# A change to a kernel

A Trainium2 kernel in raw Bass. Each change is traced through the code before it is run; then its result is given, and at the end why.

## The inputs

From the reference program:

~~~python
kernel_name = 'mk_flamingo_gated_d2_seqx_r8_b63ef2'
~~~

The reference program's inputs, by name, type and shape:

~~~text
x: float32 [8, 256, 256]
ctx_2048: float32 [8, 64, 256]
g_xattn: float32 [2]
g_ffn: float32 [2]
L0_xattn_Wq: float32 [256, 256]
L0_xattn_Wg: float32 [256, 256]
L0_xattn_bg: float32 [256]
L0_xattn_Wkv: float32 [512, 256]
L0_xattn_Wo: float32 [256, 256]
L0_ffn_router_w: float32 [8, 256]
L0_ffn_w_gate: float32 [8, 256, 176]
L0_ffn_w_up: float32 [8, 256, 176]
L0_ffn_w_down: float32 [8, 176, 256]
L0_ffn_sw_gate: float32 [256, 704]
L0_ffn_sw_up: float32 [256, 704]
L0_ffn_sw_down: float32 [704, 256]
L0_ffn_shared_gate_w: float32 [256]
L1_xattn_Wq: float32 [256, 256]
L1_xattn_bq: float32 [256]
L1_xattn_Wkv: float32 [256, 512]
L1_xattn_bkv: float32 [512]
L1_xattn_Wp: float32 [256, 256]
L1_xattn_bp: float32 [256]
L1_ffn_router_w: float32 [16, 256]
L1_ffn_gate_w: float32 [16, 176, 256]
L1_ffn_up_w: float32 [16, 176, 256]
L1_ffn_down_w: float32 [16, 256, 176]
L1_ffn_shared_gate_w: float32 [704, 256]
L1_ffn_shared_up_w: float32 [704, 256]
L1_ffn_shared_down_w: float32 [256, 704]
L1_ffn_se_gate_w: float32 [1, 256]
~~~

## The kernel

This version passes the check below. Parts that the changes do not touch are left out, as marked.

~~~python
import math
from contextlib import ExitStack
import concourse.bass as bass
from concourse import mybir
F32 = mybir.dt.float32
F16 = mybir.dt.float16
I16 = mybir.dt.int16
I32 = mybir.dt.int32
U32 = mybir.dt.uint32
ACT = mybir.ActivationFunctionType
ALU = mybir.AluOpType
AX = mybir.AxisListType.X
P = 128
D = 256
# ... lines 15 to 26 left out
def gated_flamingo(nc, a, out):
# ... lines 28 to 50 left out
    with ExitStack() as ctx:
# ... lines 52 to 55 left out
        PS = ctx.enter_context(nc.psum_tensor("PS", [P, 8, 512], F32))
# ... lines 57 to 165 left out
        def at_least(eng, s, base, n):
            if isinstance(base, int) and base + n <= 0:
                return
            assert isinstance(base, int) or n > 0, "a wait on a register's value has to be positive"
            if isinstance(s, Count):
                s, n = s.sem, n + s.start
            if isinstance(base, int):
                if base + n > 0:
                    eng.wait_ge(s, base + n)
            else:
                eng.wait_ge(s, base + n)
# ... lines 177 to 813 left out
                at_least(dve, s_hh[l], 0, s - 1)
                up = PS[0:r, 2 * u + 1, :] if k < SFULL else PS[SREM:2 * SREM, 2 * u, :]
                nc.vector.scalar_tensor_tensor(wk1[0:r, 2 + u, :], up, 1 / SW, wk1[0:r, u, :],
                                               ALU.mult, ALU.mult).then_inc(s_h[l].sem, 1)
            def shared_low(s):
                u, r = s % 2, (P if s % KSH < SFULL else SREM)
                at_least(dve, s_hh[l], 0, s + 1)
                at_least(dve, s_d[l], 0, s + 1 - HR)
                low = wkh[:, HR + s % HR, :] if r == P else wkh[SREM:2 * SREM, s % HR, :]
                nc.vector.tensor_tensor(low, wk1[0:r, 2 + u, :], wkh[0:r, s % HR, :],
                                        ALU.subtract).then_inc(s_hl[l].sem, 1)
            for s in range(max(HALF + 3, FIRST_STEPS[l])):
                if s == HALF + 2:
                    shared_out(0)
                route_part_dve(dve, l, s)
                if s < HALF:
                    shared_product(s)
                if 1 <= s < HALF + 1:
                    shared_low(s - 1)
            def low_x(base, s):
                at_least(dve, e_xh[l], base, s + 1)
                nc.vector.tensor_tensor(wkh[:, 2 * (s % 2) + 1, :], PS[:, 4 + s % 2, :], wkh[:, 2 * (s % 2), :],
                                        ALU.subtract).then_inc(e_xl[l].sem, 1)
                j = slice(2 * (base + s), 2 * (base + s) + 2) if isinstance(base, int) else bass.ds(base * 2 + 2 * s, 2)
                v = s % 2
                nc.vector.tensor_tensor(wtmp[v][:, :, 0:n_], xg[l][s % XR[l]][:, :, D:D + n_], expert_of[l][:, j, :], ALU.mult)
                dve.drain()
                nc.vector.tensor_reduce(wv[v], wtmp[v][:, :, 0:n_], AX, ALU.add)
                dve.drain()
            def group(base, s):
                u = s % 2
                if inside(base, s, 0, NG[l] - 1):
                    low_x(base, s + 1)
                if inside(base, s, 0, NG[l]):
                    at_least(dve, e_silu[l], base, s + 1)
                    for n in range(2):
                        last = nc.vector.scalar_tensor_tensor(wk1[:, 2 + u, n * EI:(n + 1) * EI], PS[:, 2 * u + n, EI:EG],
                                                              wv[u][:, n:n + 1], wk1[:, u, n * EI:(n + 1) * EI],
                                                              ALU.mult, ALU.mult)
                    last.then_inc(e_h[l].sem, 1)
                if inside(base, s, 1, NG[l] + 1):
                    at_least(dve, e_hh[l], base, s)
                    nc.vector.tensor_tensor(wkh[:, 7 - 2 * u, 0:2 * P], PS[:, 6, 0:2 * P], wkh[:, 6 - 2 * u, 0:2 * P],
                                            ALU.subtract)
                    nc.vector.tensor_tensor(wkh[LOW_AT:LOW_AT + EREM, 6 - 2 * u, 2 * P:4 * P], PS[0:EREM, 6, 2 * P:4 * P],
                                            wkh[0:EREM, 6 - 2 * u, 2 * P:4 * P], ALU.subtract).then_inc(e_hl[l].sem, 1)
                if inside(base, s, 2, NG[l] + 2):
                    at_least(dve, e_d[l], base, s - 1)
                    at_least(dve, e_st[l][u], base * 8, 16 * ((s - 2) // 2))
                    nc.vector.tensor_copy(yb[u], PS[:, 7, :]).then_inc(e_y[l].sem, 1)
            nc.vector.memset(wkh[LOW_AT - 32:LOW_AT, 4::2, 2 * P:4 * P], 0.0)
            dve.drain()
            low_x(0, 0)
            steps(dve, NG[l] + 2, XR[l], XR[l], 3, group)
            for s in range(HALF, NSH + 3):
                i = s - HALF
                if i >= KSH + 2 and (s - 2) % KSH == 0:
                    shared_out((s - 2) // KSH - 1)
                if s < NSH:
                    shared_product(s)
                if l == 0:
                    ahead_dve(dve, i)
                if HALF + 1 <= s < NSH + 1:
                    shared_low(s - 1)
                if l == 0 and 1 <= i < 1 + NT - LATE:
                    combine(i - 1)
                if l == 1 and i <= LAST_PAIRS:
                    combine_pairs(i)
                if l == 0 and i in STATS_STEPS:
                    b = STATS_STEPS.index(i)
                    stats(*range(4 * b, 4 * b + 4))
                    if b == 0:
                        stats_end(0, EARLY)
            return combine
        p_v = sem("p_v"); p_vq = sem("p_vq"); p_vT = sem("p_vT"); p_sv = sem("p_sv"); p_wh = sem("p_wh")
        p_k = sem("p_k"); p_kq = sem("p_kq"); p_kT = sem("p_kT"); p_kd = sem("p_kd"); p_kpad = sem("p_kpad"); p_kf = sem("p_kf"); p_ks = sem("p_ks")
        q_xn = sem("q_xn"); q_xT = sem("q_xT"); q_xh = sem("q_xh"); q_xl = sem("q_xl"); q_ps = sem("q_ps")
        q_frac = sem("q_frac"); q_int = sem("q_int"); q_T = sem("q_T"); q_ready = sem("q_ready")
        h_qk = sem("h_qk"); h_max = sem("h_max"); h_exp = sem("h_exp")
        h_pT = [sem(f"h_pT{u}") for u in range(4)]; h_pv = sem("h_pv")
# ... lines 894 to 900 stand in the diff
                eng.wait_ge(h_pT[n % 4], 16 * (n // 4 + 1))
        GROUPS = NT // 2
        GSTEPS = 2 * PAIRS
        q_row = q_t = xn32[:, 0:2 * D]
        q_hl = xn32[:, 4 * D:6 * D].bitcast(F16).rearrange("p (h n) -> p h n", h=2)
        small = slotv
        q_ic = xn32[:, 8 * D:16 * D].bitcast(F16).rearrange("p (t n) -> p t n", t=2)[:, :, 0:4 * D]
        q_i = q_ic.rearrange("p t (h i d) -> p t h i d", i=4, d=HD)
        o_n = [xn32[:, 2 * D:4 * D], wk1[:, 3, :]]
        q_s = small[:, 2:4, :]
        o_sum = [small[:, 6 + u] for u in range(2)]
        h_nb = [small[:, 10 + u, 0:2] for u in range(3)]
        h_any = [wk1[:, u // 2, u % 2 * (CTX // 2):(u % 2 + 1) * (CTX // 2)].bitcast(F16) for u in range(6)]
        q_iT = [w.bitcast(F16).rearrange("p (g n) -> p g n", n=P) for w in
                (*(xnf[:, 12 + 2 * u:14 + 2 * u, :].rearrange("p t d -> p (t d)") for u in range(2)), xn32[:, 10 * D:12 * D])]
        h_h = [wkh[:, 2 * u:2 * u + 2].rearrange("p a b -> p (a b)") for u in range(4)] + \
            [xnf[:, 2 * u:2 * u + 2, :].rearrange("p t d -> p (t d)").bitcast(F16) for u in range(4)]
        h_p, h_T = h_h[0::2], h_h[1::2]
        h_count = [p_.bitcast(I16) for p_ in h_p]
        k_store = xnf[:, 4:12, :].rearrange("p t d -> p (t d)").bitcast(F16)
        k_rows = [k_store[:, 8 * P * t:8 * P * (t + 1)] for t in range(KT)]
        kf = xnf[:, 12:16, :].rearrange("p t d -> p (t d)")
        def values_pe_products(pe):
            pe.wait_ge(lo_done, 5)
            for m in range(C):
                last = mm3(PS[:, 6 + m, :], lambda i, c: wkv[:, i, c, D + m * P:D + (m + 1) * P],
                           lambda j, c: ctxT[:, j, c, :])
            last.then_inc(p_v, 1)
        v_bank = PS[:, 7, :].bitcast(F16).rearrange("p (m t n) -> p m t n", m=C, t=KT)
        v_rows = [wk1[:, m, 0:CTX // 2].bitcast(F16) for m in range(C)]
        vf = [xnf[:, 8 + 2 * m:10 + 2 * m, :].rearrange("p r d -> p (r d)") for m in range(C)]
        def values_pe_transposes(pe):
            pe.wait_ge(p_vq, 1)
            for m in range(C):
                for t in range(KT):
                    last = nc.tensor.transpose(v_bank[:, m, t], v_rows[m][:, t * P:(t + 1) * P], idh[:, :])
            last.then_inc(p_vT, 1)
        def values_act_weights(act):
            act.wait_ge(p_sv, 1)
            for c in range(C):
                last = nc.scalar.activation(wqp[:, 0, c, D:2 * D], w1v[:, c, 3 * D:4 * D], ACT.Copy,
                                            scale=svw[:, c:c + 1])
            last.then_inc(p_wh, 1)
        def values_act_copies(act):
            act.wait_ge(p_vT, 1)
            for l in range(2):
                act.wait_ge(zeroed[l], 16)
            for m in range(C):
                nc.scalar.activation(Vi[:, :, m * P:(m + 1) * P], v_bank[:, m], ACT.Copy)
        def values_dve_scales(dve):
            dve.wait_ge(p_v, 1)
            for m in range(C):
                nc.vector.tensor_scalar(vf[m], PS[:, 6 + m, :], 1 / SW, bv[:, m:m + 1], ALU.mult, ALU.add)
            dve.drain()
            for m in range(C):
                nc.vector.tensor_reduce(sv[:, m:m + 1], vf[m], AX, ALU.max, apply_absolute_value=True)
            dve.drain()
            nc.vector.tensor_scalar(sv[:, :], sv[:, :], 1 / 127.0, 1e-8, ALU.mult, ALU.max)
            dve.drain()
            nc.vector.tensor_scalar(svw[:, :], sv[:, :], SW * 128.0, None, ALU.mult).then_inc(p_sv, 1)
            nc.vector.reciprocal(sm[:, 7, 0:C], sv[:, :])
        def values_dve_integers(dve):
            dve.drain()
            for m in range(C):
                nc.vector.tensor_scalar(vf[m], vf[m], sm[:, 7, m:m + 1], MAGIC, ALU.mult, ALU.add)
            dve.drain()
            for m in range(C):
                last = nc.vector.tensor_scalar(v_rows[m], vf[m], -MAGIC, None, ALU.add)
            last.then_inc(p_vq, 1)
        def values_dve_weights(dve):
            dve.wait_ge(p_wh, 1)
            for c in range(C):
                nc.vector.scalar_tensor_tensor(wqp[:, 1, c, D:2 * D], w1v[:, c, 3 * D:4 * D], svw[:, c:c + 1],
                                               wqp[:, 0, c, D:2 * D], ALU.mult, ALU.subtract)
        def keys_pe_products(pe, j):
            if j > 0:
                pe.wait_ge(p_kf, j)
            for t in (2 * j, 2 * j + 1):
                bank = PS[:, 7, t % 2 * D:(t % 2 + 1) * D]
                for c in range(C):
                    for n, (i, h) in enumerate(HL):
                        nc.tensor.matmul(bank, ctxT[:, i, c, t * P:(t + 1) * P], wkv[:, h, c, 0:D],
                                         start=(t % 2 == 0 and c == 0 and n == 0), stop=False, skip_group_check=True)
                last = bias_rows(bank, brow[:, BK, :], skip=True)
            last.then_inc(p_k, 1)
        def keys_act_rows(act, j):
            act.wait_ge(p_k, j + 1)
            nc.scalar.activation(kf[:, 2 * j * D:2 * (j + 1) * D], PS[:, 7, :], ACT.Copy).then_inc(p_kf, 1)
        def keys_dve_scales(dve, j):
            s_, r_ = sm[:, 8 + 2 * j:10 + 2 * j, :], sm[:, 4 + 2 * j:6 + 2 * j, :]
            dve.wait_ge(p_kf, j + 1)
            nc.vector.tensor_reduce(s_, kf[:, 2 * j * D:2 * (j + 1) * D].rearrange("p (t h d) -> p t h d", h=HEADS, d=HD),
                                    AX, ALU.max, apply_absolute_value=True)
            dve.drain()
            nc.vector.tensor_scalar(s_, s_, 1.0 / SW / 127.0, 1e-8, ALU.mult, ALU.max)
            dve.drain()
            nc.vector.reciprocal(r_, s_)
            dve.drain()
            nc.vector.tensor_scalar(r_, r_, 1.0 / SW, None, ALU.mult).then_inc(p_ks, 1)
        def keys_pe_transposes(pe, t):
            if t == 0:
                pe.wait_ge(p_kf, 2)
            else:
                pe.wait_ge(p_kd, t)
            pe.wait_ge(p_kq, t // 2 + 1)
            for g in range(PAIRS):
                last = nc.tensor.transpose(PS[:, 7, :].bitcast(F16)[:, g * P:(g + 1) * P],
                                           k_rows[t][:, g * P:(g + 1) * P], idh[:, :])
            last.then_inc(p_kT, 1)
        def keys_act(act, t):
            act.wait_ge(p_kT, t + 1)
            for i in range(2):
                last = nc.scalar.activation(kT[i][:, :, t * P:(t + 1) * P],
                                            PS[:, 7, i * 256:(i + 1) * 256].bitcast(F16)
                                            .rearrange("p (g n) -> p g n", n=P), ACT.Copy, scale=-1.0)
            last.then_inc(p_kd, 1)
        def keys_apart(dve):
            at_least(dve, p_kd, 0, KT)
            for u in range(2):
                at_least(dve, e_st[0][u], 0, 16 * len(range(u, NG[0], 2)))
            nc.vector.memset(kT_odd[0:P // 2], 0.0)
            for i in range(2):
                nc.vector.tensor_copy(kT_odd[P // 2:P, 4 * i:4 * i + 4, :], kT[i][P // 2:P])
            dve.drain()
            for i in range(2):
                last = nc.vector.memset(kT[i][P // 2:P], 0.0)
            last.then_inc(p_kpad, 1)
        def deviations_dve(dve, n, first, end):
# ... lines 1029 to 1036 stand in the diff
            at_least(pe, q_ready, 0, 2 * G)
            for n in range(4):
                last = nc.tensor.transpose(q_bank[:, n * P:(n + 1) * P], q_row[:, n * P:(n + 1) * P], idf[:, :])
            last.then_inc(q_xT, 1)
        def query_products(pe, G, j):
            at_least(pe, q_xl, 0, G + 1)
            out_ = q_bank[:, j * D:(j + 1) * D]
            mm3(out_, lambda i, c: q_hl[:, i, (2 * j + c) * P:(2 * j + c + 1) * P],
                lambda i, c: wqp[:, i, c, 0:D], more=True)
            last = bias_rows(out_, brow[:, BQ, :])
            if j == 1:
# ... lines 1048 to 1053 stand in the diff
                last = nc.tensor.transpose(q_bank.bitcast(F16)[:, g * P:(g + 1) * P],
                                           q_ic[:, t % 2, g * P:(g + 1) * P], idh[:, :])
            last.then_inc(q_T, 1)
        def queries_act(act, G):
            at_least(act, q_xT, 0, G + 1)
            at_least(act, q_ps, 0, G)
            nc.scalar.activation(q_hl[:, 0, :], q_bank, ACT.Copy).then_inc(q_xh, 1)
        def query_copies(act, t):
            at_least(act, q_T, 0, t + 1)
            at_least(act, h_qk, 0, 2 * (t - 2) * PAIRS)
            nc.scalar.activation(q_iT[t % 3].rearrange("p g n -> p (g n)"), q_bank.bitcast(F16),
                                 ACT.Copy).then_inc(q_ready, 1)
        def queries_low(dve, G):
            at_least(dve, q_xh, 0, G + 1)
            at_least(dve, q_ps, 0, G)
            nc.vector.tensor_tensor(q_hl[:, 1, :], q_bank, q_hl[:, 0, :], ALU.subtract).then_inc(q_xl, 1)
        q4 = q_bank.rearrange(heads2, h=HEADS, d=HD)
        def query_largest(dve, G):
            at_least(dve, q_ps, 0, G + 1)
            at_least(dve, q_int, 0, 2 * G)
            nc.vector.tensor_reduce(q_s, q4, AX, ALU.max, apply_absolute_value=True)
        def query_scales(dve, G):
            dve.drain()
            nc.vector.tensor_scalar(q_s, q_s, 0.25 / SW / 127.0, 1e-8, ALU.mult, ALU.max)
            dve.drain()
            nc.vector.reciprocal(small[:, 0:2, :], q_s)
        def query_fractions(dve, G):
            dve.drain()
            nc.vector.tensor_tensor(q_t.rearrange(heads2, h=HEADS, d=HD), q4, bc(small[:, 0:2, :], HD),
                                    ALU.mult).then_inc(q_frac, 1)
        def ahead_pe(pe, i):
            if i == 8:
                at_least(pe, e_y[0], 0, NG[0])
                queries_pe(pe, 0)
            if i == 10:
                for j in range(2):
                    query_products(pe, 0, j)
            if i == 13:
                query_transposes(pe, 0)
        def ahead_act(act, i):
            if i == 8:
                queries_act(act, 0)
            if i == 13:
                query_copies(act, 0)
        def ahead_dve(dve, i):
            if i == 6:
                deviations_dve(dve, 3, 0, EARLY)
            if i == 5:
                keys_apart(dve)
            if i == 7:
                nc.vector.memset(q_i[:, :, :, 3, :], 0.0)
            if i == 9:
                queries_low(dve, 0)
            if i == 11:
# ... lines 1108 to 1121 stand in the diff
                if pair == 0:
                    at_least(pe, q_ready, 0, t + 1)
                for h in range(2):
                    at_least(pe, h_exp, 0, 2 * s + h + 1 - LB)
                    keys = kT_odd[:, pair, :] if h else kT[pair // 4][:, pair % 4, :]
                    nc.tensor.matmul(PS[:, (2 * s + h) % LB, :], q_iT[t % 3][:, pair, :], keys, start=True, stop=True).then_inc(h_qk, 1)
            def weighted(s):
# ... lines 1129 to 1137 stand in the diff
                        last = nc.tensor.matmul(w_bank[t % 2][:, head * HD:(head + 1) * HD],
                                                h_T[s % 4][:, (h * KT + k) * P:(h * KT + k + 1) * P],
                                                Vi[:, k, head * HD:(head + 1) * HD], start=(k == 0), stop=(k == KT - 1))
# ... lines 1141 to 1147 stand in the diff
            def project(o, j):
                at_least(pe, o_lo, 0, o + 1)
                out_ = o_bank[:, j * D:(j + 1) * D]
                mm3(out_, lambda i, c: o_hl[:, i, (2 * j + c) * P:(2 * j + c + 1) * P],
                    lambda i, c: wqp[:, i, c, D:2 * D], more=True)
                last = bias_rows(out_, brow[:, BP, :])
                if j == 1:
                    last.then_inc(o_y, 1)
            at_least(pe, s_h[0], 0, NSH)
            pe.wait_ge(p_kpad, 1)
            for s in range(AHEAD):
                logits(s)
            at_least(pe, s_accr[0], 0, BLK)
# ... lines 1161 to 1168 stand in the diff
                if G is not None:
                    queries_pe(pe, G)
                for j in range(2):
                    G = query_step(s, PRODUCTS + j)
                    if G is not None:
                        query_products(pe, G, j)
                    G = query_step(s, BACK + 2 * j)
                    if G is not None:
                        query_transposes(pe, 2 * G + j)
                o = output_step(s, 5)
                if o is not None:
                    output_transposes(o)
                for j in range(2):
                    o = output_step(s, 8 + j)
                    if o is not None:
                        project(o, j)
            for k in range(BEHIND):
                weighted(NQ - BEHIND + k)
                if k < 3:
                    route_turn(pe, 1, k)
                if 1 <= k:
                    route_logits(pe, 1, k - 1)
            last_ = GROUPS - 1
            output_transposes(last_)
            route_turn(pe, 1, 3)
            route_turn(pe, 1, 4)
            project(last_, 0)
            project(last_, 1)
            route_logits(pe, 1, 3)
            for k in range(5, NT // 2):
                route_turn(pe, 1, k)
                route_logits(pe, 1, k - 1)
            route_logits(pe, 1, NT // 2 - 1)
        def attn1_act(act):
            def exponentials(s):
                u, pair, v = s % 3, s % PAIRS, (s // PAIRS) % 2
                wait_transposed(act, s - 4)
                if s == 2:
                    at_least(act, c_used[0], 0, NT)
                for h in range(2):
                    head = 2 * pair + h
                    at_least(act, h_max, 0, 2 * s + h + 1)
                    nc.scalar.activation(h_count[s % 4][:, h * CTX:(h + 1) * CTX], PS[:, (2 * s + h) % LB, :], ACT.Exp, scale=-1.0, bias=h_nb[u][:, h:h + 1],
                                         accum_out=o_sum[v][:, head:head + 1]).then_inc(h_exp, 1)
            def output_high(o):
                at_least(act, o_T, 0, o + 1)
                at_least(act, o_y, 0, o)
                nc.scalar.activation(o_hl[:, 0, :], o_bank, ACT.Copy, scale=FRAC).then_inc(o_hi, 1)
            at_least(act, s_hl[0], 0, NSH)
            at_least(act, s_d[0], 0, NSH)
            for s in range(NQ):
                t, pair = s // PAIRS, s % PAIRS
                exponentials(s)
                if s == 1:
                    query_copies(act, 1)
                G = query_step(s, HIGH_Q)
                if G is not None:
                    queries_act(act, G)
                for j in range(2):
                    G = query_step(s, COPIES + 2 * j)
                    if G is not None:
                        query_copies(act, 2 * G + j)
                o = output_step(s, 6)
                if o is not None:
                    output_high(o)
            route_even(act, 1, 0)
            route_even(act, 1, 1)
            route_high(act, 1, 0)
            route_even(act, 1, 2)
            route_high(act, 1, 1)
            at_least(act, h_pv, 0, NQ)
            route_even(act, 1, 3)
            route_high(act, 1, 2)
            route_even(act, 1, 4)
            output_high(GROUPS - 1)
            route_high(act, 1, 3)
            route_even(act, 1, 5)
            route_high(act, 1, 4)
            route_even(act, 1, 6)
            route_high(act, 1, 5)
# ... lines 1249 to 1251 left out
        def attn1_dve(dve, combine):
            def maxima(s):
                at_least(dve, h_exp, 0, 2 * (s - 3) + 2)
                for h in range(2):
                    at_least(dve, h_qk, 0, 2 * s + h + 1)
                    nc.vector.tensor_scalar(h_any[(2 * s + h) % 6], PS[:, (2 * s + h) % LB, :], LEVELS, None, ALU.add, ALU.min,
                                            accum_out=h_nb[s % 3][:, h:h + 1]).then_inc(h_max, 1)
            def normalised(t):
                at_least(dve, h_pv, 0, (t + 1) * PAIRS)
# ... lines 1261 to 1263 left out
                nc.vector.tensor_tensor(o_n[t // 2 % 2][:, t % 2 * D:(t % 2 + 1) * D].rearrange("p (h d) -> p h d", d=HD),
                                        w_bank[t % 2].rearrange("p (h d) -> p h d", d=HD), bc(small[:, 4], HD),
                                        ALU.mult).then_inc(o_norm, 1)
            def output_low(o):
                at_least(dve, o_hi, 0, o + 1)
                at_least(dve, o_y, 0, o)
                nc.vector.scalar_tensor_tensor(o_hl[:, 1, :], o_bank, FRAC, o_hl[:, 0, :],
                                               ALU.mult, ALU.subtract).then_inc(o_lo, 1)
            def update(o):
                at_least(dve, o_y, 0, o + 1)
                xt = x_sb[:, 2 * o:2 * o + 2, :].rearrange("p t d -> p (t d)")
                nc.vector.scalar_tensor_tensor(xt, o_bank, tgw[:, 1:2], xt, ALU.mult, ALU.add).then_inc(o_x, 1)
            for s in range(NQ):
                t, pair = s // PAIRS, s % PAIRS
# ... lines 1278 to 1286 left out
                if pair == BEHIND + 1 and 1 <= t <= NT:
                    normalised(t - 1)
                G = query_step(s, LOW_Q)
                if G is not None:
                    queries_low(dve, G)
                G = query_step(s, LARGEST)
                if G is not None:
                    query_largest(dve, G)
                G = query_step(s, SCALES)
                if G is not None:
                    query_scales(dve, G)
                G = query_step(s, FRACTIONS)
# ... lines 1299 to 1326 left out
            output_low(GROUPS - 1)
# ... lines 1328 to 1332 left out
            update(GROUPS - 1)
# ... lines 1334 to 1393 left out
        def split_turn(s):
            free = [r for r in range(NQ) if all(query_step(r, j) is None for j in (ROWS, *range(PARTS, PARTS + 4)))]
# ... lines 1396 to 1538 left out
        def query_integers(pl, t):
# ... lines 1540 to 1542 left out
            at_least(pl, q_frac, 0, t // 2 + 1)
# ... lines 1544 to 1577 left out
        def attn1_pool(pl, inverse_deviation):
            for s in range(NQ):
# ... lines 1580 to 1586 left out
                G = query_step(s, ROWS)
# ... lines 1588 to 1591 left out
                for j in range(2):
                    G = query_step(s, PARTS + 2 * j)
                    if G is not None:
                        query_integers(pl, 2 * G + j)
                    G = query_step(s, PARTS + 1 + 2 * j)
# ... lines 1597 to 2014 left out
~~~

## The check

Each version is built for the chip and then run in the instruction-level simulator with its race detector on. The run must end, and the outputs must be finite and agree with the reference within bounds. A version can fail by a data race, a semaphore race, a deadlock, NaN or inf, wrong values, a read of memory that it has not written, or a refusal by the build. The simulator fills memory that was never written with NaN and refuses most reads of bytes that still belong to an earlier tile.

## Change 1, to the kernel above

~~~diff
--- before.py
+++ after.py
@@ -894,7 +894,7 @@
         o_norm = sem("o_norm"); o_T = sem("o_T"); o_hi = sem("o_hi"); o_lo = sem("o_lo"); o_y = sem("o_y"); o_x = sem("o_x")
         PAIRS = HEADS // 2
         NQ = NT * PAIRS
-        AHEAD, BEHIND, LB = 2, 4, 5
+        AHEAD, BEHIND, LB = 2, 4, 6
         STEPS = NQ + 2 * PAIRS
         def wait_transposed(eng, n):
             if n >= 0:
@@ -1029,8 +1029,8 @@
             dve.wait_ge(rstd_ready, n)
             nc.vector.scalar_tensor_tensor(nmr[:, first:end], mv[:, first:end, 0], -1.0, rstd[:, first:end],
                                            ALU.mult, ALU.mult).then_inc(nm_ready, 1)
-        o_bank, q_bank = PS[:, 5, :], PS[:, 7, :]
-        w_bank = PS[:, 6, 0:D], PS[:, 5, 0:D]
+        o_bank = q_bank = PS[:, 7, :]
+        w_bank = PS[:, 6, 0:D], PS[:, 6, D:2 * D]
         heads2 = "p (t h d) -> p t h d"
         def queries_pe(pe, G):
             at_least(pe, q_xn, 0, G + 1)
@@ -1048,6 +1048,7 @@
                 last.then_inc(q_ps, 1)
         def query_transposes(pe, t):
             at_least(pe, q_int, 0, t + 1)
+            at_least(pe, o_x, 0, t // 2 - 1)
             if t % 2:
                 at_least(pe, q_ready, 0, t)
             for g in range(PAIRS):
@@ -1108,14 +1109,18 @@
                 query_largest(dve, 0)
                 query_scales(dve, 0)
                 query_fractions(dve, 0)
-        ROWS, TO_PE, HIGH_Q, LOW_Q, PRODUCTS, LARGEST, SCALES, FRACTIONS, PARTS, BACK, COPIES = 0, 0, 2, 4, 4, 7, 8, 9, 11, 12, 13
+        ROWS, TO_PE, HIGH_Q, LOW_Q, PRODUCTS, LARGEST, SCALES, FRACTIONS, PARTS, BACK, COPIES = 0, 0, 1, 3, 3, 6, 6, 7, 9, 11, 12
         def chain_start(G):
-            return max((GSTEPS - 1) * (G - 1), GSTEPS * (G - 1) - 3)
+            return max(0, GSTEPS * (G - 1) - 1)
         def query_step(s, job):
             return next((G for G in range(1, GROUPS) if chain_start(G) + job == s), None)
         def output_step(s, j):
             o = s // GSTEPS - 1
             return o if s % GSTEPS == j and o >= 0 else None
+        def weighted_at(w):
+            if w > 0 and w % PAIRS == 0:
+                return ()
+            return (w - 1, w) if w > 1 and w % PAIRS == 1 else (w,) if w >= 0 else ()
         def attn1_pe(pe):
             def logits(s):
                 t, pair = s // PAIRS, s % PAIRS
@@ -1129,9 +1134,7 @@
                 t, pair = s // PAIRS, s % PAIRS
                 wait_transposed(pe, s)
                 if pair == 0:
-                    at_least(pe, o_norm, 0, t - 1)
-                    if t % 2:
-                        at_least(pe, o_x, 0, t // 2)
+                    at_least(pe, o_norm, 0, t)
                 for h in range(2):
                     head = 2 * pair + h
                     for k in range(KT):
@@ -1141,7 +1144,7 @@
                 last.then_inc(h_pv, 1)
             def output_transposes(o):
                 at_least(pe, o_norm, 0, 2 * o + 2)
-                at_least(pe, o_x, 0, o)
+                at_least(pe, q_frac, 0, min(o + 3, GROUPS))
                 for n in range(4):
                     last = nc.tensor.transpose(o_bank[:, n * P:(n + 1) * P], o_n[o % 2][:, n * P:(n + 1) * P], idf[:, :])
                 last.then_inc(o_T, 1)
@@ -1161,8 +1164,8 @@
             for s in range(NQ):
                 if s + AHEAD < NQ:
                     logits(s + AHEAD)
-                if s >= BEHIND:
-                    weighted(s - BEHIND)
+                for w in weighted_at(s - BEHIND):
+                    weighted(w)
                 if s == 0:
                     query_transposes(pe, 1)
                 G = query_step(s, TO_PE)
~~~

### Trace

1. The hunks in order.
- `LB` goes from 5 to 6, so the logits ring covers PSUM banks 0..5.
- `o_bank` moves from bank 5 to bank 7, shared with `q_bank`. `w_bank[1]` moves from bank 5 to the upper half of bank 6.
- `query_transposes` gains a wait on `o_x`.
- The job offsets and `chain_start` change, and `weighted_at` is new.
- In `weighted`, the wait becomes `o_norm >= t` and its `o_x` wait goes.
- `output_transposes` loses `o_x >= o` and gains `q_frac >= min(o + 3, GROUPS)`.
- The PE loop iterates over `weighted_at(s - BEHIND)`.

2. Sizes. `q_iT` holds 512 fp32, which is 1024 fp16 or eight groups of 128, so `PAIRS` is 8 and `GSTEPS` is 16. `NT` is not printed; G stands for `GROUPS`, so `NT` = 2G and `NQ` = 16G.

3. Logits ring. Step s writes banks (2s)%6 and (2s+1)%6 after `h_exp >= 2s + h + 1 - 6`. For s=2 this is banks 4 and 5 with no effective exp wait. For s=3 it is banks 0 and 1 after counts 1 and 2, exactly the exponentials of step 0. `maxima` and `exponentials` both index by `LB`, and each exp waits for its maximum, so `h_exp` covers both readers. Does bank 5 still belong to layer 0 at s=2? `logits(0)` and `logits(1)` use banks 0..3, and `at_least(pe, s_accr[0], 0, BLK)` stands before `logits(2)`. The old kernel gave bank 5 to attention behind that same wait. `h_any` has its own modulus of 6 and `h_nb` its own of 3; neither follows `LB`.

4. Bank 6. Can `weighted` of tile t write while the DVE reads tile t-1 from the other half? The Trainium skill's PSUM page says that engines collide by bank and quadrant, even on disjoint columns. `at_least(pe, o_norm, 0, t)` at pair 0 means that `normalised(0)` through `normalised(t-1)` have finished. Each head's group runs start to stop without another group open, so a later `start` clears only bits of finished sums. Bank 6 is serialized for these users.

5. Does that tighter wait deadlock? `weighted_at(8)` is empty and `weighted_at(9)` gives (8, 9). At w=0 and w=1 single products run, so no index is skipped or doubled. Product 8t is issued at PE step 8t+5; the DVE runs `normalised(t-1)` at its step 8t+5 and needs `h_pv >= 8t`, met by product 8t-1 at PE step 8t+3. `maxima(8t+5)` needs logits issued at PE step 8t+3. The final in-loop w is 16G-5, whose residue is 3, so the tail starts correctly at NQ-4.

6. Chain timing. `chain_start` gives 0, 15, 31, 47 for G=1..4. For group 2: rows and transposes 15, high 16, low 18, products 18 and 19, largest 21, scales 21, fractions 22, back 26 and 28, copies 27 and 29. Largest precedes scales in the DVE loop, and `query_scales` begins with `dve.drain()`. The sharing of step 21 therefore keeps the read after the write ordered.

7. Bank 7, query side to output side. `output_transposes(0)` at PE step 21 waits for `q_frac >= 3`, so fractions of group 2, the last reader of `q4`, have finished. Is this a cycle? DVE step 22 needs `logits(22)`, issued at PE step 20, and exp 19; group 2's products were issued at PE step 19. It is not a cycle. For the last values the `min` holds the target at `GROUPS`, which is the number of increments.

8. Bank 7, output side back to the queries. `query_transposes(4)` waits `o_x >= 1`, update 0. Generally group g waits for g-1 updates, including output g-2 in the same window. For t=1, 2, 3 the target is at most 0 and `at_least` returns. The exact DVE step of `update` is left out. Projection is at offsets 8 and 9 and the wait at offset 10, after `logits(s+2)`, so an update at DVE offsets 10 to 12 gives no cycle; printed lines show none later.

9. Next chain on bank 7. `queries_pe(g)` waits `q_ready >= 2g`, both copies of the previous group. At s=0, `query_transposes(1)` precedes `queries_pe(1)`; at ACT step 1 `query_copies(1)` precedes `queries_act(1)`. Those orders agree.

10. The removed `o_x >= o`. For o=1..G-2 the preceding update is covered by the query wait of step 8. For o=G-1 no query chain remains. Is update G-2 ordered before the new transposes? They wait `o_norm >= 2G`, incremented by `normalised(NT-1)`, which must follow the loop because in-loop t ends at NT-1 and calls t-1. The update belongs to an earlier position on the DVE, if its left-out step lies inside the loop. The Trainium skill's PSUM page calls the VectorE queue strict FIFO, and `last.then_inc` throughout uses the same completion rule.

11. Last copies before `output_transposes(G-2)`. Its PE step is 16(G-1)+5, and the logits wait there requires exp 16(G-1)+4. `query_copies(2G-1)` sits at ACT step 16(G-1)-3, earlier on a strict FIFO queue. Bank 7 is free.

12. SBUF neighbours. `q_row` and `q_t` are one buffer; the Pool writes rows of group 2 at step 15, after the integer work of group 1 at steps 9 to 12. `q_iT` copies 2g wait for logits of tile 2g-3, long issued. `o_n` alternates by output and its next writer follows a later `h_pv`.

13. Tail. `route_turn(pe, 1, 3)` and `(4)` stand between `output_transposes(last_)` and `project(last_, 0)`, where bank 7 is now live. Turns 0..2 run beside weighted products of the odd last tile, now in bank 6. Do the turns write bank 6 or 7? Their definitions are left out, so this cannot be decided; it remains the principal danger, and would be a race.

14. Weighing. The printed waits close the bank sharing in both directions and leave no cycle. The riskiest access is the output transpose into bank 7, closed against queries by `at_least(pe, q_frac, 0, min(o + 3, GROUPS))` and in return by `at_least(pe, o_x, 0, t // 2 - 1)`. The forecast is a pass, with the unseen routing banks as the reservation.

Verdict before the run: it passes the check (chance of passing: 60 in 100).

### Result

The version passed the check. It also gave the right result on a Trainium2 chip.

## Why change 1 passed

A near version failed with a data race:

~~~text
PsumBankConflict: PSUM bank conflict (core 0): DVE READ(PS) and the earlier PE WRITE(PS) both use PSUM bank 6, partitions 0-31, and nothing orders them: the earlier instruction is PE instruction #2230 and engine DVE is only synchronized with PE instructions through #2202.
Prior Instruction I-10488 :  PE Matmult out=[dt.float32@PS_set+3376:[[4096, 128], [1, 16]]] in=[dt.float16@sb_Vi_set+816:[[1024, 128], [1, 16]], dt.float16@sb_wkh_set+3968:[[4096, 128], [1, 128]]] start_tensor_calc=False stop_tensor_calc=True tile_size=(128, 128) tile_position=(0, 0)  update:S[h_pv]++1
[cut]
~~~

From that version to this one:

~~~diff
--- before.py
+++ after.py
@@ -1118,4 +1118,8 @@
             o = s // GSTEPS - 1
             return o if s % GSTEPS == j and o >= 0 else None
+        def weighted_at(w):
+            if w > 0 and w % PAIRS == 0:
+                return ()
+            return (w - 1, w) if w > 1 and w % PAIRS == 1 else (w,) if w >= 0 else ()
         def attn1_pe(pe):
             def logits(s):
@@ -1131,5 +1135,5 @@
                 wait_transposed(pe, s)
                 if pair == 0:
-                    at_least(pe, o_norm, 0, t - 1)
+                    at_least(pe, o_norm, 0, t)
                 for h in range(2):
                     head = 2 * pair + h
@@ -1161,6 +1165,6 @@
                 if s + AHEAD < NQ:
                     logits(s + AHEAD)
-                if s >= BEHIND:
-                    weighted(s - BEHIND)
+                for w in weighted_at(s - BEHIND):
+                    weighted(w)
                 if s == 0:
                     query_transposes(pe, 1)
~~~

The easiest break was bank 6, now holding both output accumulators: `w_bank = PS[:, 6, 0:D], PS[:, 6, D:2 * D]`. The kernel before the change had the odd tile in bank 5, so PE could start tile t after `o_norm >= t - 1` while DVE still normalised tile t-1. The near version kept that wait with the shared bank.

Its message names a PE matmul at offset 3376. Bank 6 starts at 3072, so the write is at column 304: the upper half, column 48 within it, head 3, pair 1 of an odd tile. The DVE reader is not printed; it is likely `normalised(t - 1)` reading the lower half. That call waits for `h_pv >= t * PAIRS`, which does not cover tile t's products.

`at_least(pe, o_norm, 0, t)` puts every earlier normalisation before tile t's first product; h_pv already orders each normalisation after its own tile. `weighted_at` moves product 8t from PE step 8t+4 to 8t+5, and products stay in order; the new wait without this delay was not run. The deciding rule is in the message and in the skill's PSUM page: two engines may not use one bank and quadrant at once, even on disjoint columns. Bank 7 is closed by the `q_frac` wait before output transposes and the `o_x` wait before query transposes.

The trace in hindsight. The forecast was right. Step 4 decided it: disjoint halves of bank 6 still conflict, and `o_norm >= t` orders them. Step 5 supplied the matching schedule check. Steps 8 and 10 rested on the left-out place of `update` in the DVE loop, and step 13 on the left-out routing definitions. The pass shows that neither produced a deadlock or a race in the simulator; the correct chip result agrees but does not by itself prove every ordering.

To carry over. When two accumulators are packed into one PSUM bank, recount each wait between the matmuls and the engine that reads the other accumulator: a wait that allowed one tile of overlap across two banks is one count too low, although the columns are disjoint.
